# Re-timing of the seven-product RNN input pipeline from group pair 6 on: operand sums and splits, bank seeding, PSUM column tiling, and the SBUF re-layout of its result

A Trainium2 kernel in raw Bass, reviewed for correctness before it was run.

## The reference

~~~python
import numpy as np
import jax
import jax.numpy as jnp
def _softmax(x, axis=-1):
    return jax.nn.softmax(x, axis=axis)
def _gelu(x):
    return jax.nn.gelu(x, approximate=True)
def _silu(x):
    return jax.nn.silu(x)
def _sigmoid(x):
    return jax.nn.sigmoid(x)
def _layernorm(x, axis=-1, eps=1e-05):
    m = jnp.mean(x, axis=axis, keepdims=True)
    v = jnp.var(x, axis=axis, keepdims=True)
    return (x - m) / jnp.sqrt(v + eps)
def _scatter_add(tgt, idx, src, axis=0):
    return tgt.at[idx].add(src)
def _segment_sum(src, seg, n):
    return jax.ops.segment_sum(src, seg, n)
kernel_name = 'mk_cond_resid_d2_seqx_r2_a05498'
def setup_inputs(seed: int=0):
    np.random.seed(seed)
    _w = jnp.asarray
    def _rec_inputs():
        import jax
        import jax.numpy as jnp
        _rk = jax.random.key(seed)
        x = -0.000125 + 0.9999 * jax.random.normal(jax.random.fold_in(_rk, 1), (32, 128, 512), jnp.float32)
        _lenS = 128 - jax.random.randint(jax.random.fold_in(_rk, 7), (32,), 0, max(1, 128 // 4) + 1, jnp.int32)
        _lenS2 = 128 - jax.random.randint(jax.random.fold_in(_rk, 8), (32,), 0, max(1, 128 // 4) + 1, jnp.int32)
        cond_1024 = -0.00493535 + 1.00056 * jax.random.normal(jax.random.fold_in(_rk, 11), (32, 512), jnp.float32)
        return (x, cond_1024)
    x, cond_1024 = _rec_inputs()
    def _L0_cond_setup():
        import jax, jax.numpy as jnp
        import numpy as np
        N, T, D, H = (64, 256, 512, 512)
        key = jax.random.key(seed)
        k1, k2, k3, k4 = jax.random.split(key, 4)
        x = jax.random.normal(k1, (N, T, D), dtype=jnp.float32)
        h0 = jax.random.normal(k2, (N, H), dtype=jnp.float32)
        Wx = jax.random.normal(k3, (D, H), dtype=jnp.float32) / np.sqrt(D)
        Wh = jax.random.normal(k4, (H, H), dtype=jnp.float32) / np.sqrt(H)
        b = jnp.zeros((H,), dtype=jnp.float32)
        return {'x': x, 'h0': h0, 'Wx': Wx, 'Wh': Wh, 'b': b}
    _L0_cond_all = _L0_cond_setup()
    _L0_cond_in = {k: v for k, v in _L0_cond_all.items() if k in ('Wx', 'Wh', 'b')}
    del _L0_cond_all
    def _L1_cond_setup():
        import jax, jax.numpy as jnp
        import numpy as np
        import math
        N, T, D, H = (64, 256, 512, 512)
        key = jax.random.key(seed)
        k1, k2, k3, k4 = jax.random.split(key, 4)
        x = jax.random.normal(k1, (N, T, D), dtype=jnp.float32)
        h0 = jax.random.normal(k2, (N, H), dtype=jnp.float32)
        Wx = jax.random.normal(k3, (D, 4 * H), dtype=jnp.float32) / math.sqrt(D)
        Wh = jax.random.normal(k4, (H, 4 * H), dtype=jnp.float32) / math.sqrt(H)
        b = jnp.zeros((4 * H,), dtype=jnp.float32)
        return {'x': x, 'h0': h0, 'Wx': Wx, 'Wh': Wh, 'b': b}
    _L1_cond_all = _L1_cond_setup()
    _L1_cond_in = {k: v for k, v in _L1_cond_all.items() if k in ('Wx', 'Wh', 'b')}
    del _L1_cond_all
    return {'x': x, 'cond_1024': cond_1024, 'L0_cond_Wx': _L0_cond_in['Wx'], 'L0_cond_Wh': _L0_cond_in['Wh'], 'L0_cond_b': _L0_cond_in['b'], 'L1_cond_Wx': _L1_cond_in['Wx'], 'L1_cond_Wh': _L1_cond_in['Wh'], 'L1_cond_b': _L1_cond_in['b']}
def reference(x, cond_1024, L0_cond_Wx, L0_cond_Wh, L0_cond_b, L1_cond_Wx, L1_cond_Wh, L1_cond_b):
    import jax
    import jax.numpy as jnp
    def _L0_cond_ref(x, h0, Wx, Wh, b):
        import jax, jax.numpy as jnp
        import numpy as np
        N, T, D, H = (64, 256, 512, 512)
        xW = jnp.einsum('ntd,dh->nth', x, Wx) + b
        xW_t = jnp.swapaxes(xW, 0, 1)
        def step(prev_h, xw):
            next_h = jnp.tanh(prev_h @ Wh + xw)
            return (next_h, next_h)
        _, h_t = jax.lax.scan(step, h0, xW_t)
        return jnp.swapaxes(h_t, 0, 1)
    def _L1_cond_ref(x, h0, Wx, Wh, b):
        import jax, jax.numpy as jnp
        import numpy as np
        import math
        N, T, D, H = (64, 256, 512, 512)
        Hdim = h0.shape[1]
        xW = jnp.einsum('ntd,dg->ntg', x, Wx) + b
        def step(carry, xw_t):
            prev_h, prev_c = carry
            a = xw_t + prev_h @ Wh
            i = jax.nn.sigmoid(a[:, :Hdim])
            f = jax.nn.sigmoid(a[:, Hdim:2 * Hdim])
            o = jax.nn.sigmoid(a[:, 2 * Hdim:3 * Hdim])
            g = jnp.tanh(a[:, 3 * Hdim:])
            next_c = f * prev_c + i * g
            next_h = o * jnp.tanh(next_c)
            return ((next_h, next_c), next_h)
        c0 = jnp.zeros_like(h0)
        _, hs = jax.lax.scan(step, (h0, c0), jnp.swapaxes(xW, 0, 1))
        return jnp.swapaxes(hs, 0, 1)
    x = x + _L0_cond_ref(x, cond_1024, L0_cond_Wx, L0_cond_Wh, L0_cond_b)
    x = x + _L1_cond_ref(x, cond_1024, L1_cond_Wx, L1_cond_Wh, L1_cond_b)
    return x
_drawn_inputs = setup_inputs
def setup_inputs(seed=0):
    import zlib
    import numpy as np
    out = dict(_drawn_inputs(seed))
    spreads = {'L0_cond_b': (0.0, 0.1), 'L1_cond_b': (0.0, 0.295)}
    factors = {}
    for name, (base, spread) in spreads.items():
        noise = np.random.default_rng([zlib.crc32(name.encode()), seed]).standard_normal(out[name].shape)
        drawn = base * np.exp(spread * noise) if base else spread * noise
        out[name] = jnp.asarray(drawn.astype(out[name].dtype))
    for name, factor in factors.items():
        out[name] = (out[name] * factor).astype(out[name].dtype)
    return out
~~~

## The kernel before

This version passed the check below.

Parts that the change does not touch are left out, as marked.

~~~python
from contextlib import ExitStack
import concourse.bass as bass
from concourse import mybir
ALU = mybir.AluOpType
ACT = mybir.ActivationFunctionType
F32 = mybir.dt.float32
F16 = mybir.dt.float16
BF16 = mybir.dt.bfloat16
I32 = mybir.dt.int32
P = 128
TG = 4
DMA = 16
LAG = 7
NX = 8
N0 = 2
S1 = 6
G1 = S1 // TG
S2 = 20
G2 = S2 // TG
S3 = 120
R0 = 14
RG = R0 // TG
RS = R0 + 2
XQ = 6
GX = 2 * XQ
def rnn_lstm_kernel(nc, x, h0, WxR, WhR, bR, WxL, WhL, bL, out):
    B, T, D = x.shape
    H = WhR.shape[0]
    J = H // P
    G = WhL.shape[1] // H
    GH = G * H
    GU = G * P
    NG = T // TG
    assert D == H and B * J == P and TG * B == P and J == TG and GU == 512 and B == 32
    ctx = ExitStack()
    with ctx:
        def sb(name, shape, dt=F32):
            return ctx.enter_context(nc.sbuf_tensor(name, shape, dt))
        def bank(name):
            return ctx.enter_context(nc.psum_tensor(name, [P, 512], F32))
        def sem(name):
            return ctx.enter_context(nc.semaphore(name))
# ... lines 43 to 99 left out
        OF_H, OF_X = 0, 1
        X_PEAK = 7
        R_PEAK = 8 + NG
# ... lines 103 to 113 left out
        HALF = 2 * P
# ... lines 115 to 244 left out
        END = T + LAG
        EXCHANGE_R = 0
        EXCHANGE = {OF_H: 1, OF_X: 2}
        R_SCALE_AT = 1
        R_STEPS_AT = 2
        SCALE_AT = {OF_H: 5, OF_X: 9}
        ROW_SCALE_AT = 8
        BATCHES = [(G1, 3), (4, 4), (8, 4)] + [(g, 2) for g in range(GX, NG, 2)]
        BY_PRODUCT = 3
        BATCH_AT = [SCALE_AT[OF_X], 12] + [TG * g - 6 for g, _ in BATCHES[2:BY_PRODUCT]] + [TG * g - 15 for g, _ in BATCHES[BY_PRODUCT:]]
        PRODUCT_AT, TRANSFER_AT = BATCH_AT[1:BY_PRODUCT], BATCH_AT[BY_PRODUCT:]
        EXCHANGE_BEHIND = {BATCHES[i][0] - 6: i for i in range(BY_PRODUCT, len(BATCHES))}
        TURN_X_AT = {2: 1}
        TURN_X_AT.update({4 * g - 4: g for g in range(3, GX)})
        PEAK_AT = {4 * g - 19: [g] for g in range(8, NG)}
        W_LOW_AT = {6: [(OF_H, 0), (OF_H, 1)], 7: [(OF_H, 2), (OF_H, 3)], 9: [(OF_X, 0)], 10: [(OF_X, 1)], 11: [(OF_X, 3)]}
        W_LOW_LATE_AT = {10: [(OF_X, 2)]}
        R_LOW_AT = {5: OF_X, 13: OF_H}
        PEAK_ON_ACT_AT = {3: [1], 7: [2], 8: [3], 9: [4], 10: [5, 6, 7]}
        W_BOUND_AT = {1: [(OF_H, 0)], 2: [(OF_H, 1)], 3: [(OF_H, 2)], 4: [(OF_H, 3)], 6: [(OF_X, 0)], 7: [(OF_X, 1), (OF_X, 2)], 8: [(OF_X, 3)]}
        W_HIGH_AT = {5: [(OF_H, 0)], 6: [(OF_H, 1), (OF_H, 2)], 7: [(OF_H, 3)], 9: [(OF_X, 1), (OF_X, 2)], 10: [(OF_X, 3)]}
        W_HIGH_LATE_AT = {8: [(OF_X, 0)]}
        R_HIGH_AT = {5: OF_X, 11: OF_H}
        X16_AT = {12: RG}
        X16_AT.update({4 * g - 2: g for g in range(RG + 1, GX)})
        XW_AT = {27: (0, 1), 28: (2,), 29: (3, 4), 30: (5,), 31: (6, 7)}
        XW_HALVES_AT = {32: (0, 1), 33: (2, 3)}
        BIAS_X_AT = 30
        X_ORDER = (1, 5, 6, 2, 7, 3, 4)
        LAST_PRODUCTS = 8
        STEP_0_AT = {2: [0], 3: [1], 4: [2], 5: [3]}
        Y_SCALE_AT = {6: 0, 7: 1}
        Y_HALVES_AT = {11: G1}
        Y_HALVES_AT.update({4 * g + 4: g for g in range(G1 + 1, G2)})
        T_ORDER = (1, 3, 2, 4)
        T_MADE_AT = {14 + i: range(3 * i, min(32, 3 * i + 3)) for i in range(11)}
        T_HIGH_AT = {k: [(T_ORDER[i // 2], i % 2)] for i, k in enumerate((17, 18, 19, 21, 22, 23, 24, 25))}
        T_LOW_AT = T_HIGH_AT
        TURN_FIRST = range(R0, S2 + LAG - 1)
        CONST_AT = 23
        W_STEPS = 5
        X_STEPS = 4
        R_STEPS = 6
# ... lines 288 to 296 left out
        IN_PAIRS = S2 + LAG - 1
        LAST_PAIR = (T - S2) // 2 - 1
# ... lines 299 to 375 left out
        def load_x(eng, g):
            for j, src in enumerate(sliced_dram(x, g * TG)):
                eng.dma_start(xb[g % NX][quarter(j), :, :], src).then_inc(x_in[g % NX], DMA)
        @block.sync
        def _(sp):
# ... lines 381 to 400 left out
            def peaks_to_row(i):
                first, count = BATCHES[i]
                sp.wait_ge(x_peaked, first + count - G1)
                if i == BY_PRODUCT:
                    sp.wait_ge(t_split, 8)
                wait(sp, row_reduced, i - BY_PRODUCT)
                sp.dma_start(peak_row,
                             peaks[:, X_PEAK + first:X_PEAK + first + count]).then_inc(row_loaded, DMA)
            def peaks_to_all(i):
                n = i - BY_PRODUCT
                sp.wait_ge(row_reduced, n + 1)
                wait(sp, scale_step, X_STEPS * (i - 1) + 1 if n > 0 else 0)
                sp.dma_start(peak_wide[:, :], peak_largest.unsqueeze(1).broadcast_to([1, P, 1])).then_inc(wide_loaded, DMA)
            def spread_bias_x():
                sp.wait_ge(t_split, 4)
                sp.dma_start(bias_x, bR.rearrange("(o n) -> o n", o=1).broadcast_to([P, H])).then_inc(bias_x_loaded, DMA)
            def x_inputs(q, half):
                sp.wait_ge(x_out, 2 * (q - XQ) + half + 1)
                sp.wait_ge(xin_zeroed, 1)
                if q > XQ:
                    sp.wait_ge(r_seeded, seeds_of_r(8 * (q - 1) + 4 * half + 3))
                for t in range(TG):
                    for j in range(J):
                        sp.dma_start(xin[quarter(j), 4 * half + t, 0, :],
                                     x_wide[half][quarter(t), j * P:(j + 1) * P]).then_inc(xin_loaded[half], DMA)
            for g in range(NG - 1):
                if g == 3:
                    spread_bias_x()
                if g % 2 == 0 and XQ <= g // 2 + 1 < NG // 2:
                    x_inputs(g // 2 + 1, 1)
                if g % 2 == 1 and XQ <= (g + 3) // 2 < NG // 2:
                    x_inputs((g + 3) // 2, 0)
                if g in EXCHANGE_BEHIND:
                    peaks_to_row(EXCHANGE_BEHIND[g])
                    peaks_to_all(EXCHANGE_BEHIND[g])
                sp.wait_ge(out_done, TG * (g + 1))
                for j, dst in enumerate(sliced_dram(out, g * TG)):
                    sp.dma_start(dst, xb[g % NX][quarter(j), :, :]).then_inc(stored, DMA)
                if g + NX < NG:
                    sp.wait_ge(stored, DMA * J * (g + 1))
                    load_x(sp, g + NX)
            sp.wait_ge(out_done, T - 1)
            for j, dst in enumerate(sliced_dram(out, T - TG)):
                sp.dma_start(dst[:, 0:TG - 1, :], xb[(NG - 1) % NX][quarter(j), 0:TG - 1, :]).then_inc(stored, DMA)
            sp.wait_ge(out_done, T)
            for j in (0, 1):
# ... lines 447 to 450 left out
        def _(pool):
# ... lines 452 to 463 left out
            def add_y(r):
                g, t = group(r)
                if t == 0:
                    x_loaded(pool, g)
                    x_is_turned(pool, g)
                    wait(pool, x_peaked, g + 1 - G1)
                pool.wait_ge(rnn_h, r + 1)
                nc.gpsimd.tensor_tensor(xb[g % NX][:, t, :], xb[g % NX][:, t, :], h_r[r % 2][:, :], ALU.add).then_inc(y_done, 1)
# ... lines 472 to 533 left out
            def wxr_piece(i):
# ... lines 535 to 540 left out
                pool.wait_ge(xw_whole, J)
                wait(pool, xw_made, i - J)
                v = xw.rearrange("p (c k h n) -> p c k h n", c=2, k=2, h=2)
                out, a, b = {1: ((0, 0), (0, 1), (0, 0)), 3: ((0, 1), (1, 0), (0, 1)),
                             2: ((1, 0), (1, 0), (0, 0)), 4: ((1, 1), (1, 1), (1, 0))}[T_ORDER[i - J]]
                nc.gpsimd.tensor_tensor(v[:, out[0], :, out[1], :], v[:, a[0], :, a[1], :], v[:, b[0], :, b[1], :],
                                        ALU.subtract).then_inc(xw_made, 1)
            def bias_x_difference():
                pool.wait_ge(bias_x_loaded, DMA)
                nc.gpsimd.tensor_tensor(bias_x[:, HALF:2 * HALF], bias_x[:, HALF:2 * HALF], bias_x[:, 0:HALF],
                                        ALU.subtract).then_inc(bias_x_done, 1)
            def zeros_beside_xin():
                pool.wait_ge(xw_split, J)
                nc.gpsimd.memset(xin[:, :, :, :], 0.0).then_inc(xin_zeroed, 1)
            def x_sum(q, n):
                top, bottom = x_row(2 * q), x_row(2 * q + 1)
                done = 4 * (q - XQ)
                def block(i):
                    return x_sums[:, (i - 1) * HALF:i * HALF]
                if n == 1:
                    pool.wait_ge(xg_turned, 2 * (q - XQ) + 2)
                    wait(pool, xs_split, 4 * (q - XQ))
                else:
                    pool.wait_ge(xs_summed, done + (1, 3, 2).index(n) if n != 4 else done + 3)
                a, b, op = {1: (bottom[:, 0:HALF], bottom[:, HALF:2 * HALF], ALU.add),
                            3: (top[:, 0:HALF], bottom[:, 0:HALF], ALU.subtract),
                            2: (block(1), top[:, 0:HALF], ALU.subtract),
                            4: (top[:, HALF:2 * HALF], block(2), ALU.subtract)}[n]
                nc.gpsimd.tensor_tensor(block(n), a, b, op).then_inc(xs_summed, 1)
            for k in range(END):
                if k == T:
                    y_in_blocks(T - 2)
                if 0 <= k - LAG < T - 1:
                    add_out(k - LAG)
                if R0 <= k < RS:
                    add_bias_r16(k)
                for i in T_MADE_AT.get(k, []):
                    t_piece(i)
                if k == CONST_AT:
                    constants()
                if S2 <= k - 2 < T - 2 and k % 2 == 0:
                    y_in_blocks(k - 2)
                if k < T:
                    add_yT(k)
                    add_y(k)
                for i in XW_AT.get(k, []):
                    wxr_piece(i)
                if k == BIAS_X_AT:
                    bias_x_difference()
                if k == max(XW_HALVES_AT) + 1:
                    zeros_beside_xin()
                if ahead(k, 12) is not None:
                    x_sum(ahead(k, 12), 1)
                    x_sum(ahead(k, 12), 3)
                if ahead(k, 11) is not None:
                    x_sum(ahead(k, 11), 2)
                    x_sum(ahead(k, 11), 4)
        @block.scalar
        def _(act):
            act.dma_start(h0n[:, :], h0.rearrange("b (j u) -> j b u", j=J)).then_inc(s_h0, DMA)
            act.dma_start(bias_rows_r, bR.rearrange("(j u) -> j u", j=J)).then_inc(s_bias_r, DMA)
            act.dma_start(bias_rows_l.rearrange("j (g u) -> j g u", g=G),
                          bL.rearrange("(g j u) -> j g u", g=G, j=J)).then_inc(s_bias_l, DMA)
            act.wait_ge(ones_done, 1)
            nc.scalar.activation(table_first[:, :], ones[:, 0:1], ACT.Sigmoid)
            act.wait_ge(bias_mm, 1)
# ... lines 607 to 614 left out
            def x16_hi(g):
# ... lines 616 to 619 left out
                nc.scalar.activation(x16[0][g % 2][:, :, :], xT[g % 2][:, :, :, :].rearrange("p k t b -> p k (t b)"), ACT.Copy,
                                     scale=g_scale_r[:, OF_X, g:g + 1]).then_inc(x16_high, 1)
            def y_scale(g):
                first, end = N0 if g == 0 else 0, min(TG, S1 - TG * g)
# ... lines 624 to 637 left out
            def y_pair_hi(s):
# ... lines 639 to 642 left out
                act.wait_ge(t_split, 4)
                wait(act, pair_mm, (s - S2) // 2 - 3)
                nc.scalar.activation(y_pair(yS[0][g % 2], t), y_pair_f32(g, t), ACT.Copy,
                                     scale=g_scale[:, OF_X, g:g + 1]).then_inc(y_high, 1)
# ... lines 647 to 712 left out
            def other_half_out(r):
                g, t = group(r)
                act.wait_ge(rnn_mm, r + 1)
                wait(act, rnn_pre, r - 1 - R0)
                nc.scalar.activation(xr[r % 2][0:64, :], ps_r[r % 2][64:128, P:2 * P], ACT.Copy, scale=unscale_r[64:128, g:g + 1])
                nc.scalar.activation(xr[r % 2][64:128, :], ps_r[r % 2][0:64, P:2 * P], ACT.Copy,
# ... lines 719 to 725 left out
                g, t = group(r)
                act.wait_ge(rnn_pre, r - 1 - R0)
                group_scales(act, g)
                if r == RS:
                    act.wait_ge(bias_r_zeros, 1)
                nc.scalar.activation(ps_r[r % 2][:, 0:2 * P], bias_r_0[:, :], ACT.Copy,
                                     scale=g_inverses[:, 3, g:g + 1]).then_inc(r_seeded, 1)
            def seed_xin(r):
                act.wait_ge(rnn_pre, r - 1 - R0)
                act.wait_ge(xin_loaded[r % 8 // TG], DMA * J * TG * (r // 8 - XQ + 1))
                nc.scalar.activation(ps_r[r % 2][:, 0:2 * P], xin[:, r % 8, :, :].rearrange("p z u -> p (z u)"),
                                     ACT.Copy).then_inc(r_seeded, 1)
            def wxr_high(k):
                act.wait_ge(xw_made, 4)
                act.wait_ge(t_split, 8)
                chunk = slice(k * H, (k + 1) * H)
                nc.scalar.activation(tx[0][:, chunk], xw[:, chunk], ACT.Copy).then_inc(xw_high, 1)
            def x_rows_high(q):
                act.wait_ge(xg_turned, 2 * (q - XQ) + 2)
                group_scales(act, 2 * q)
                if q == XQ:
                    input_product_done(act, S2 - 1)
                    act.wait_ge(y_split, G2 - G1)
                else:
                    x_products_done(act, q - 1, 4)
                scale = g_scale_r[:, OF_X, 2 * q:2 * q + 1]
                nc.scalar.activation(xs_top[0], x_row(2 * q), ACT.Copy, scale=scale).then_inc(xs_high, 1)
                nc.scalar.activation(xs_22[0], x_row(2 * q + 1)[:, HALF:2 * HALF], ACT.Copy, scale=scale).then_inc(xs_high, 1)
            def x_sums_high(q, i):
                act.wait_ge(xs_summed, 4 * (q - XQ + 1))
                cols = slice(i * 2 * HALF, (i + 1) * 2 * HALF)
                nc.scalar.activation(xs_sums[0][:, cols], x_sums[:, cols], ACT.Copy,
                                     scale=g_scale_r[:, OF_X, 2 * q:2 * q + 1]).then_inc(xs_high, 1)
            def seed_xa(q):
                act.wait_ge(bias_x_done, 1)
                if q == XQ:
                    act.wait_ge(x_bank_written, 1)
                nc.scalar.activation(ps_x[0][:, 0:HALF], bias_x[:, 0:HALF], ACT.Copy,
                                     scale=g_inverses[:, 3, 2 * q:2 * q + 1]).then_inc(xa_seeded, 1)
# ... lines 765 to 767 left out
            def copy_xm1(q):
                x_products_done(act, q, 1)
                nc.scalar.activation(ps_x[0][:, HALF:2 * HALF], ps_x[0][:, 0:HALF], ACT.Copy).then_inc(xm1_copied, 1)
            def take_xm5(q):
                x_products_done(act, q, 5)
                wait(act, xd_sum, q - XQ)
                nc.scalar.activation(xm5_wide, ps_x[1][:, HALF:2 * HALF], ACT.Copy).then_inc(xm5_out, 1)
            def copy_xu2(q):
                x_products_done(act, q, 6)
                nc.scalar.activation(ps_x[1][:, 0:HALF], ps_x[0][:, HALF:2 * HALF], ACT.Copy).then_inc(xu2_copied, 1)
            def take_x(q, half):
                x_products_done(act, q, 4 if half else 3)
                wait(act, xin_loaded[half], DMA * J * TG * (q - XQ))
                nc.scalar.activation(x_wide[half], ps_x[half][:, :], ACT.Copy).then_inc(x_out, 1)
            def rnn_h_hi(r):
                g = (r + 1) // TG
                act.wait_ge(rnn_hT, r + 2)
                act.wait_ge(rnn_mm, r + 1)
                group_scales(act, g)
                nc.scalar.activation(hT_r_hi[:, :, :], hT_r[:, :, :], ACT.Copy, scale=g_scale_r[:, OF_H, g:g + 1]).then_inc(rnn_hi, 1)
            def seed_l(s):
                g, _ = group(s)
# ... lines 790 to 797 left out
            def gates_from_psum(s):
                act.wait_ge(lstm_mm, s + 1)
                wait(act, lstm_h, s)
                sums = ps_l[s % 4]
                nc.scalar.activation(gates[:, 0:2 * P], sums[:, 0:2 * P], ACT.Sigmoid, scale=unscale_l(s)).then_inc(lstm_act, 1)
# ... lines 803 to 815 left out
            def rnn_tanh(r):
                if r < R0:
                    act.wait_ge(rnn_mm, r + 1)
                else:
                    act.wait_ge(rnn_pre, r + 1 - R0)
                wait(act, y_done, r - 1)
                nc.scalar.activation(h_r[r % 2][:, :], ps_r[r % 2][:, 0:P] if r < R0 else pre_r[:, :], ACT.Tanh).then_inc(rnn_h, 1)
            for k in range(END):
# ... lines 824 to 885 left out
                    seed_a(pair_at(k + 1))
                if RS <= k + 2 < 8 * XQ:
                    seed_r(k + 2)
                if 8 * XQ <= k + 2 < T:
                    seed_xin(k + 2)
                if R0 - 1 <= k < T - 1:
                    rnn_h_hi(k)
                for i in XW_HALVES_AT.get(k, []):
                    wxr_high(i)
                if ahead(k, 10) is not None:
                    x_rows_high(ahead(k, 10))
                    seed_xa(ahead(k, 10))
                if ahead(k, 9) is not None:
                    copy_xm1(ahead(k, 9))
                    x_sums_high(ahead(k, 9), 0)
                    seed_xd(ahead(k, 9))
                if ahead(k, 8) is not None:
                    take_xm5(ahead(k, 8))
                    x_sums_high(ahead(k, 8), 1)
                if ahead(k, 7) is not None:
                    copy_xu2(ahead(k, 7))
                if ahead(k, 4) is not None:
                    take_x(ahead(k, 4), 0)
                if ahead(k, 3) is not None:
                    take_x(ahead(k, 3), 1)
                if k in Y_SCALE_AT:
# ... lines 912 to 929 left out
        def _(dve):
# ... lines 931 to 938 left out
            def turn_x(g):
# ... lines 940 to 946 left out
                nc.vector.transpose(xT[g % 2][:, :, :, :].rearrange("p k t b -> p t k b"),
                                    xb[g % NX][:, :, :].rearrange("p t (l k) -> p t k l", k=J)).then_inc(x_turned, 1)
            def turn_block(g):
                x_loaded(dve, g)
                if g - GX >= 5:
                    dve.wait_ge(yT_done, TG * (g - 4))
                elif g - GX >= 3:
                    dve.wait_ge(yT_done, TG * (g - 4))
                    dve.wait_ge(x16_split, g - 5 + 1 - RG)
                nc.vector.transpose(x_T(g).rearrange("p k t b -> p t k b"),
                                    xb[g % NX][:, :, :].rearrange("p t (l k) -> p t k l", k=J)).then_inc(xg_turned, 1)
            def wxr_low(k):
                dve.wait_ge(xw_high, k + 1)
                chunk = slice(k * H, (k + 1) * H)
                nc.vector.tensor_tensor(tx[1][:, chunk], xw[:, chunk], tx[0][:, chunk], ALU.subtract).then_inc(xw_split, 1)
            def x_rows_low(q):
                dve.wait_ge(xs_high, 4 * (q - XQ) + 2)
                scale = g_scale_r[:, OF_X, 2 * q:2 * q + 1]
                nc.vector.scalar_tensor_tensor(out=xs_top[1], in0=x_row(2 * q), scalar=scale, in1=xs_top[0],
                                               op0=ALU.mult, op1=ALU.subtract).then_inc(xs_split, 1)
                nc.vector.scalar_tensor_tensor(out=xs_22[1], in0=x_row(2 * q + 1)[:, HALF:2 * HALF], scalar=scale, in1=xs_22[0],
                                               op0=ALU.mult, op1=ALU.subtract).then_inc(xs_split, 1)
            def x_sums_low(q, i):
                dve.wait_ge(xs_high, 4 * (q - XQ) + 3 + i)
                cols = slice(i * 2 * HALF, (i + 1) * 2 * HALF)
                nc.vector.scalar_tensor_tensor(out=xs_sums[1][:, cols], in0=x_sums[:, cols],
                                               scalar=g_scale_r[:, OF_X, 2 * q:2 * q + 1], in1=xs_sums[0][:, cols],
                                               op0=ALU.mult, op1=ALU.subtract).then_inc(xs_split, 1)
            def add_xm5(q):
                dve.wait_ge(xm5_out, q - XQ + 1)
                dve.wait_ge(xu2_copied, q - XQ + 1)
                x_products_done(dve, q, 2)
                nc.vector.tensor_tensor(ps_x[0][:, HALF:2 * HALF], ps_x[0][:, HALF:2 * HALF], xm5_wide, ALU.add).then_inc(xb_sum, 1)
            def add_xu3(q):
                x_products_done(dve, q, 7)
                nc.vector.tensor_tensor(ps_x[1][:, HALF:2 * HALF], ps_x[1][:, 0:HALF], xm5_wide, ALU.add).then_inc(xd_sum, 1)
            def x16_lo(g):
                dve.wait_ge(x16_high, g - RG + 1)
                nc.vector.scalar_tensor_tensor(out=x16[1][g % 2][:, :, :],
                                               in0=xT[g % 2][:, :, :, :].rearrange("p k t b -> p k (t b)"),
                                               scalar=g_scale_r[:, OF_X, g:g + 1], in1=x16[0][g % 2][:, :, :],
                                               op0=ALU.mult, op1=ALU.subtract).then_inc(x16_split, 1)
            def peak_of_x(g):
                x_loaded(dve, g)
                if g == 8:
                    dve.wait_ge(x_peaked, g - G1)
                nc.vector.tensor_reduce(peaks[:, X_PEAK + g:X_PEAK + g + 1], xb[g % NX][:, :, :].rearrange("p t u -> p (t u)"),
                                        mybir.AxisListType.X, ALU.max, apply_absolute_value=True).then_inc(x_peaked, 1)
            def y_pair_lo(s):
                g, t = group(s)
                dve.wait_ge(y_high, y_splits(s))
                nc.vector.scalar_tensor_tensor(out=y_pair(yS[1][g % 2], t), in0=y_pair_f32(g, t), scalar=g_scale[:, OF_X, g:g + 1],
                                               in1=y_pair(yS[0][g % 2], t), op0=ALU.mult, op1=ALU.subtract).then_inc(y_split, 1)
            def y_lo(g):
                dve.wait_ge(y_high, g - G1 + 1)
                nc.vector.scalar_tensor_tensor(out=in_halves(y16[1][g % 2], g), in0=in_f32(g),
                                               scalar=g_scale[:, OF_X, g:g + 1], in1=in_halves(y16[0][g % 2], g),
                                               op0=ALU.mult, op1=ALU.subtract).then_inc(y_split, 1)
            def spread(exchange, n):
                dve.wait_ge(peaks_T, exchange + 1)
                nc.vector.tensor_reduce(peak_col[0:n, :], ps_pk[0:n, 0:P], mybir.AxisListType.X, ALU.max).then_inc(peaks_col, 1)
                dve.wait_ge(peaks_col, exchange + 1)
                if exchange == 0:
                    dve.wait_ge(ident_done, 1)
                nc.vector.tensor_scalar(peak_diag[0:n, 0:n], ident[0:n, 0:n], peak_col[0:n, :], None, ALU.mult).then_inc(peaks_diag, 1)
            def unit_and_products(first, inverse_h, inverse_x, scale, least, done, steps):
                unit = factors[:, first:first + 1]
                nc.vector.tensor_scalar(unit, inverse_h, inverse_x, least, ALU.max, ALU.mult).then_inc(done, 1)
                dve.wait_ge(done, steps + 1)
                nc.vector.tensor_scalar(factors[:, first + 1:first + 3], scale[:, :], unit, None, ALU.mult).then_inc(done, 1)
            def weight_scale(of):
                col, done = slice(of, of + 1), w_step[of]
# ... lines 1019 to 1134 left out
            def hidden(s):
# ... lines 1136 to 1159 left out
                else:
                    dve.wait_ge(lstm_h, n)
                    wait(dve, lstm_hT_lo, m - 1)
                    nc.vector.scalar_tensor_tensor(out=h_lo[:, :], in0=h_l[s % 2][:, :], scalar=factor, in1=h_hi[:, :],
                                                   op0=ALU.mult, op1=ALU.subtract).then_inc(lstm_lo, 1)
                    dve.wait_ge(lstm_lo, m)
                    nc.vector.transpose(hT_lo[:, :, :], by_chunk(h_lo[:, :])).then_inc(lstm_hT_lo, 1)
            def rnn_add_r16(r):
# ... lines 1168 to 1172 left out
                nc.vector.scalar_tensor_tensor(out=pre_r[:, :], in0=ps_r[r % 2][:, 0:P], scalar=unscale_r[:, g:g + 1],
                                               in1=xr[r % 2][:, :], op0=ALU.mult, op1=ALU.add).then_inc(rnn_pre, 1)
            def rnn_h_lo(r):
                g, n = (r + 1) // TG, r + 2 - R0
                dve.wait_ge(rnn_hi, n)
                nc.vector.scalar_tensor_tensor(out=hT_r_lo[:, :, :].rearrange("p k b -> p (k b)"),
                                               in0=hT_r[:, :, :].rearrange("p k b -> p (k b)"),
                                               scalar=g_scale_r[:, OF_H, g:g + 1],
                                               in1=hT_r_hi[:, :, :].rearrange("p k b -> p (k b)"),
                                               op0=ALU.mult, op1=ALU.subtract).then_inc(rnn_lo, 1)
            def rnn_turn(r):
                dve.wait_ge(rnn_h, r + 1)
                wait(dve, yT_done, r)
                nc.vector.transpose(hT_r[:, :, :], by_chunk(h_r[r % 2][:, :])).then_inc(rnn_hT, 1)
            turn_x(0)
            start_state()
            rnn_weight_peak()
            for k in range(END):
# ... lines 1191 to 1194 left out
                        spread(EXCHANGE_R, 2)
                    if k == R_SCALE_AT + 1:
                        rnn_weight_peaks()
                    if k == SCALE_AT[OF_H]:
                        spread(EXCHANGE[OF_H], J)
                        weight_scale(OF_H)
                    if k in TURN_X_AT:
                        turn_x(TURN_X_AT[k])
                if 0 <= k - LAG:
                    cell(k - LAG)
                    if k == LAG:
                        turn_x(2)
                    if R0 <= k < T:
                        rnn_h_lo(k - 1)
                    hidden(k - LAG)
                if k in PRODUCT_AT:
                    spread(exchange_x(BATCH_AT.index(k)), BATCHES[BATCH_AT.index(k)][1])
                if k - 1 in TRANSFER_AT:
                    reduce_row(BATCH_AT.index(k - 1))
                if k == SCALE_AT[OF_X]:
                    spread(EXCHANGE[OF_X], J + BATCHES[0][1])
                for of, chunk in W_LOW_AT.get(k, []):
# ... lines 1217 to 1234 left out
                    y_pair_lo(k - 3)
                if k in X16_AT:
                    x16_lo(X16_AT[k])
                if k == ROW_SCALE_AT:
                    weight_scale(OF_X)
                if LAG <= k < T and k not in TURN_FIRST:
                    rnn_turn(k)
                if k < T and pair_at(k - 1) is not None:
                    add_u3(pair_at(k - 1))
                if ahead(k, 13) is not None:
                    turn_block(2 * ahead(k, 13))
                if ahead(k, 12) is not None:
                    turn_block(2 * ahead(k, 12) + 1)
                for i in XW_HALVES_AT.get(k, []):
                    wxr_low(i)
                if ahead(k, 10) is not None:
                    x_rows_low(ahead(k, 10))
                if ahead(k, 9) is not None:
                    x_sums_low(ahead(k, 9), 0)
                if ahead(k, 8) is not None:
                    x_sums_low(ahead(k, 8), 1)
                if ahead(k, 6) is not None:
                    add_xm5(ahead(k, 6))
                if ahead(k, 5) is not None:
                    add_xu3(ahead(k, 5))
                if k == T:
                    y_pair_lo(T - 2)
                if k == T + 1:
                    add_m5(LAST_PAIR - 1)
                    add_u3(LAST_PAIR - 1)
                if k == T + 3:
                    add_m5(LAST_PAIR)
                    add_u3(LAST_PAIR)
                for of, chunk in W_LOW_LATE_AT.get(k, []):
# ... lines 1269 to 1287 left out
        def _(pe):
# ... lines 1289 to 1395 left out
            ALL = [(0, 0, 0), (0, 0, 1), (0, 1, 0), (0, 1, 1), (1, 0, 0), (1, 0, 1)]
# ... lines 1397 to 1431 left out
            def product_r(r):
# ... lines 1433 to 1435 left out
                if t == 0:
                    pe.wait_ge(x_turned, g + 1)
                wait(pe, r_seeded, r - 1)
                for k in range(J):
                    for j in range(J):
                        last = nc.tensor.matmul(ps_r[r % 2][quarter(j), 0:P], xT[g % 2][:, k, t, :],
                                                wr_raw[OF_X][:, k * H + j * P:k * H + (j + 1) * P], start=False, stop=False,
                                                skip_group_check=True)
                last.then_inc(x_mm, 1)
            def recurrent_r(r):
                if r == 0:
                    pe.wait_ge(s_wr[OF_H], DMA)
                pe.wait_ge(rnn_hT, r + 1)
                for k in range(J):
                    for j in range(J):
                        last = nc.tensor.matmul(ps_r[r % 2][quarter(j), 0:P], hT_r[:, k, :],
                                                wr_raw[OF_H][:, k * H + j * P:k * H + (j + 1) * P], start=False, stop=(k == J - 1),
                                                skip_group_check=True)
                last.then_inc(rnn_mm, 1)
            def quadrant_of_r16(w, chunk, c):
                return w[:, chunk * H:(chunk + 1) * H].rearrange("p (m c u) -> p c m u", m=2, c=2)[:, c, :, :]
            def x_block(q, n):
                done = 4 * (q - XQ)
                if n == 1:
                    pe.wait_ge(xs_split, done + 2)
                    pe.wait_ge(xa_seeded, q - XQ + 1)
                elif n == 5:
                    if q == XQ:
                        pe.wait_ge(xw_split, J)
                    pe.wait_ge(xs_split, done + 3)
                    pe.wait_ge(xd_seeded, q - XQ + 1)
                elif n == 6:
                    pe.wait_ge(xm1_copied, q - XQ + 1)
                elif n in (2, 7):
                    pe.wait_ge(xs_split, done + 4)
                    pe.wait_ge(xm5_out, q - XQ + 1)
                    pe.wait_ge(xu2_copied, q - XQ + 1)
                elif n == 3:
                    pe.wait_ge(xb_sum, q - XQ + 1)
                else:
                    pe.wait_ge(xd_sum, q - XQ + 1)
                out = {1: (0, 0), 2: (0, 0), 6: (0, 1), 3: (0, 1), 5: (1, 1), 7: (1, 0), 4: (1, 0)}[n]
                to = ps_x[out[0]][:, out[1] * HALF:(out[1] + 1) * HALF]
                x_home, x_at = {1: (xs_top, 0), 2: (xs_top, HALF), 4: (xs_22, 0), 5: (xs_sums, 0), 6: (xs_sums, HALF),
                                7: (xs_sums, 2 * HALF), 3: (xs_sums, 3 * HALF)}[n]
                w_home, w_row, w_at = {1: (wr[OF_X], 0, 0), 2: (wr[OF_X], 2, HALF), 3: (wr[OF_X], 2, 0), 5: (tx, 0, 0),
                                       7: (tx, 0, HALF), 6: (tx, 2, 0), 4: (tx, 2, HALF)}[n]
                for x_part, w_part in ((0, 0), (0, 1), (1, 0)):
                    for k in (0, 1):
                        first = (w_row + k) * H + w_at
                        last = nc.tensor.matmul(to, x_home[x_part][:, x_at + k * P:x_at + (k + 1) * P],
                                                w_home[w_part][:, first:first + HALF], start=False,
                                                stop=(x_part == 1 and k == 1), skip_group_check=True)
                last.then_inc(xp_mm, 1)
            def recurrent_r16(r):
                if r == R0:
                    pe.wait_ge(r_split, 6)
                if r >= 8 * XQ:
                    pe.wait_ge(r_seeded, seeds_of_r(r))
                pe.wait_ge(rnn_hi, r + 1 - R0)
                for h_part, w_part in ((0, 0), (0, 1), (1, 0)):
                    if h_part == 1:
                        pe.wait_ge(rnn_lo, r + 1 - R0)
                    for k in (0, 1):
                        for p in (0, 1):
                            for c in (0, 1):
                                last = nc.tensor.matmul(ps_r[r % 2][quarter(2 * p + c), 0:2 * P],
                                                        (hT_r_hi, hT_r_lo)[h_part][:, 2 * p + k, :],
                                                        quadrant_of_r16(wr[OF_H][w_part], 2 * p + k, c), start=False,
                                                        stop=(h_part == 1 and k == 1), skip_group_check=(r >= RS))
                last.then_inc(rnn_mm, 1)
            def product_r16(r):
                g, t = group(r)
# ... lines 1509 to 1516 left out
                for x_part, w_part in ((0, 0), (0, 1), (1, 0)):
                    for k in (0, 1):
                        for p in (0, 1):
                            for c in (0, 1):
                                last = nc.tensor.matmul(ps_r[r % 2][quarter(2 * p + c), 0:2 * P],
# ... lines 1522 to 1524 left out
                                                        skip_group_check=(r >= RS))
                last.then_inc(x_mm, 1)
            def turn_peaks(exchange, cols):
                nc.tensor.matmul(ps_pk[0:cols.stop - cols.start, 0:P], peaks[:, cols], ident[:, :], start=True,
                                 stop=True).then_inc(peaks_T, 1)
            def spread_peaks(exchange, n):
                if exchange == 0:
                    pe.wait_ge(ones_done, 1)
                pe.wait_ge(peaks_diag, exchange + 1)
                nc.tensor.matmul(ps_pk[:, P:P + n], ones[0:n, :], peak_diag[0:n, 0:n], start=True, stop=True).then_inc(peaks_all, 1)
            def next_product_r(r):
                if r < R0:
# ... lines 1537 to 1665 left out
_INS = ["x", "cond_1024", "L0_cond_Wx", "L0_cond_Wh", "L0_cond_b", "L1_cond_Wx", "L1_cond_Wh", "L1_cond_b"]
def kernel(**inputs):
# ... lines 1668 to 1672 left out
    for name in _INS:
        a = np.ascontiguousarray(inputs[name])
        arrays[f"in_{name}"] = a
        args.append(nc.dram_tensor(f"in_{name}", a.shape, mybir.dt.from_np(a.dtype), kind="ExternalInput").ap())
    shape = inputs["x"].shape
    out = nc.dram_tensor("out_0", shape, F32, kind="ExternalOutput").ap()
# ... lines 1679 to 1682 left out
~~~

## The change

The change shortens the recurrent critical path by spreading the Winograd-style input product over more steps. The top rows and first two sums are split first, and the lower-right block and last two sums later, each with its own semaphore count. Every product is issued as four 32-column tiles, one per time step. The result reaches `xin` in two DMAs per time step instead of four, using both column halves of quarters 0 and 1 and leaving quarters 2 and 3 zero. `rnn_h_lo` moves ahead of `cell` so that the next recurrent product can start sooner.

~~~diff
--- before.py
+++ after.py
@@ -419,11 +419,12 @@
                 sp.wait_ge(xin_zeroed, 1)
                 if q > XQ:
                     sp.wait_ge(r_seeded, seeds_of_r(8 * (q - 1) + 4 * half + 3))
                 for t in range(TG):
-                    for j in range(J):
-                        sp.dma_start(xin[quarter(j), 4 * half + t, 0, :],
-                                     x_wide[half][quarter(t), j * P:(j + 1) * P]).then_inc(xin_loaded[half], DMA)
+                    for c in (0, 1):
+                        sp.dma_start(xin[quarter(c), 4 * half + t, :, :],
+                                     x_wide[half][quarter(t), :].rearrange("b (m c u) -> b c m u", m=2, c=2)[:, c, :, :]
+                                     ).then_inc(xin_loaded[half], DMA)
             for g in range(NG - 1):
                 if g == 3:
                     spread_bias_x()
                 if g % 2 == 0 and XQ <= g // 2 + 1 < NG // 2:
@@ -559,10 +560,10 @@
                     return x_sums[:, (i - 1) * HALF:i * HALF]
                 if n == 1:
                     pool.wait_ge(xg_turned, 2 * (q - XQ) + 2)
                     wait(pool, xs_split, 4 * (q - XQ))
-                else:
-                    pool.wait_ge(xs_summed, done + (1, 3, 2).index(n) if n != 4 else done + 3)
+                elif n in (2, 4):
+                    pool.wait_ge(xs_summed, done + n - 1)
                 a, b, op = {1: (bottom[:, 0:HALF], bottom[:, HALF:2 * HALF], ALU.add),
                             3: (top[:, 0:HALF], bottom[:, 0:HALF], ALU.subtract),
                             2: (block(1), top[:, 0:HALF], ALU.subtract),
                             4: (top[:, HALF:2 * HALF], block(2), ALU.subtract)}[n]
@@ -579,8 +580,14 @@
                 if k == CONST_AT:
                     constants()
                 if S2 <= k - 2 < T - 2 and k % 2 == 0:
                     y_in_blocks(k - 2)
+                if ahead(k, 11) is not None:
+                    x_sum(ahead(k, 11), 1)
+                    x_sum(ahead(k, 11), 2)
+                if ahead(k, 9) is not None:
+                    x_sum(ahead(k, 9), 3)
+                    x_sum(ahead(k, 9), 4)
                 if k < T:
                     add_yT(k)
                     add_y(k)
                 for i in XW_AT.get(k, []):
@@ -588,14 +595,8 @@
                 if k == BIAS_X_AT:
                     bias_x_difference()
                 if k == max(XW_HALVES_AT) + 1:
                     zeros_beside_xin()
-                if ahead(k, 12) is not None:
-                    x_sum(ahead(k, 12), 1)
-                    x_sum(ahead(k, 12), 3)
-                if ahead(k, 11) is not None:
-                    x_sum(ahead(k, 11), 2)
-                    x_sum(ahead(k, 11), 4)
         @block.scalar
         def _(act):
             act.dma_start(h0n[:, :], h0.rearrange("b (j u) -> j b u", j=J)).then_inc(s_h0, DMA)
             act.dma_start(bias_rows_r, bR.rearrange("(j u) -> j u", j=J)).then_inc(s_bias_r, DMA)
@@ -731,29 +732,33 @@
                 nc.scalar.activation(ps_r[r % 2][:, 0:2 * P], bias_r_0[:, :], ACT.Copy,
                                      scale=g_inverses[:, 3, g:g + 1]).then_inc(r_seeded, 1)
             def seed_xin(r):
                 act.wait_ge(rnn_pre, r - 1 - R0)
-                act.wait_ge(xin_loaded[r % 8 // TG], DMA * J * TG * (r // 8 - XQ + 1))
+                act.wait_ge(xin_loaded[r % 8 // TG], DMA * 2 * TG * (r // 8 - XQ + 1))
                 nc.scalar.activation(ps_r[r % 2][:, 0:2 * P], xin[:, r % 8, :, :].rearrange("p z u -> p (z u)"),
                                      ACT.Copy).then_inc(r_seeded, 1)
             def wxr_high(k):
                 act.wait_ge(xw_made, 4)
                 act.wait_ge(t_split, 8)
                 chunk = slice(k * H, (k + 1) * H)
                 nc.scalar.activation(tx[0][:, chunk], xw[:, chunk], ACT.Copy).then_inc(xw_high, 1)
-            def x_rows_high(q):
+            def x_top_high(q):
                 act.wait_ge(xg_turned, 2 * (q - XQ) + 2)
                 group_scales(act, 2 * q)
                 if q == XQ:
                     input_product_done(act, S2 - 1)
                     act.wait_ge(y_split, G2 - G1)
                 else:
+                    x_products_done(act, q - 1, 2)
+                nc.scalar.activation(xs_top[0], x_row(2 * q), ACT.Copy,
+                                     scale=g_scale_r[:, OF_X, 2 * q:2 * q + 1]).then_inc(xs_high, 1)
+            def x_22_high(q):
+                if q > XQ:
                     x_products_done(act, q - 1, 4)
-                scale = g_scale_r[:, OF_X, 2 * q:2 * q + 1]
-                nc.scalar.activation(xs_top[0], x_row(2 * q), ACT.Copy, scale=scale).then_inc(xs_high, 1)
-                nc.scalar.activation(xs_22[0], x_row(2 * q + 1)[:, HALF:2 * HALF], ACT.Copy, scale=scale).then_inc(xs_high, 1)
+                nc.scalar.activation(xs_22[0], x_row(2 * q + 1)[:, HALF:2 * HALF], ACT.Copy,
+                                     scale=g_scale_r[:, OF_X, 2 * q:2 * q + 1]).then_inc(xs_high, 1)
             def x_sums_high(q, i):
-                act.wait_ge(xs_summed, 4 * (q - XQ + 1))
+                act.wait_ge(xs_summed, 4 * (q - XQ) + 2 + 2 * i)
                 cols = slice(i * 2 * HALF, (i + 1) * 2 * HALF)
                 nc.scalar.activation(xs_sums[0][:, cols], x_sums[:, cols], ACT.Copy,
                                      scale=g_scale_r[:, OF_X, 2 * q:2 * q + 1]).then_inc(xs_high, 1)
             def seed_xa(q):
@@ -776,9 +781,9 @@
                 x_products_done(act, q, 6)
                 nc.scalar.activation(ps_x[1][:, 0:HALF], ps_x[0][:, HALF:2 * HALF], ACT.Copy).then_inc(xu2_copied, 1)
             def take_x(q, half):
                 x_products_done(act, q, 4 if half else 3)
-                wait(act, xin_loaded[half], DMA * J * TG * (q - XQ))
+                wait(act, xin_loaded[half], DMA * 2 * TG * (q - XQ))
                 nc.scalar.activation(x_wide[half], ps_x[half][:, :], ACT.Copy).then_inc(x_out, 1)
             def rnn_h_hi(r):
                 g = (r + 1) // TG
                 act.wait_ge(rnn_hT, r + 2)
@@ -891,15 +896,17 @@
                 if R0 - 1 <= k < T - 1:
                     rnn_h_hi(k)
                 for i in XW_HALVES_AT.get(k, []):
                     wxr_high(i)
+                if ahead(k, 11) is not None:
+                    seed_xa(ahead(k, 11))
                 if ahead(k, 10) is not None:
-                    x_rows_high(ahead(k, 10))
-                    seed_xa(ahead(k, 10))
+                    x_top_high(ahead(k, 10))
+                    x_sums_high(ahead(k, 10), 0)
                 if ahead(k, 9) is not None:
                     copy_xm1(ahead(k, 9))
-                    x_sums_high(ahead(k, 9), 0)
                     seed_xd(ahead(k, 9))
+                    x_22_high(ahead(k, 9))
                 if ahead(k, 8) is not None:
                     take_xm5(ahead(k, 8))
                     x_sums_high(ahead(k, 8), 1)
                 if ahead(k, 7) is not None:
@@ -958,17 +965,19 @@
             def wxr_low(k):
                 dve.wait_ge(xw_high, k + 1)
                 chunk = slice(k * H, (k + 1) * H)
                 nc.vector.tensor_tensor(tx[1][:, chunk], xw[:, chunk], tx[0][:, chunk], ALU.subtract).then_inc(xw_split, 1)
-            def x_rows_low(q):
-                dve.wait_ge(xs_high, 4 * (q - XQ) + 2)
-                scale = g_scale_r[:, OF_X, 2 * q:2 * q + 1]
-                nc.vector.scalar_tensor_tensor(out=xs_top[1], in0=x_row(2 * q), scalar=scale, in1=xs_top[0],
-                                               op0=ALU.mult, op1=ALU.subtract).then_inc(xs_split, 1)
-                nc.vector.scalar_tensor_tensor(out=xs_22[1], in0=x_row(2 * q + 1)[:, HALF:2 * HALF], scalar=scale, in1=xs_22[0],
+            def x_top_low(q):
+                dve.wait_ge(xs_high, 4 * (q - XQ) + 1)
+                nc.vector.scalar_tensor_tensor(out=xs_top[1], in0=x_row(2 * q), scalar=g_scale_r[:, OF_X, 2 * q:2 * q + 1],
+                                               in1=xs_top[0], op0=ALU.mult, op1=ALU.subtract).then_inc(xs_split, 1)
+            def x_22_low(q):
+                dve.wait_ge(xs_high, 4 * (q - XQ) + 3)
+                nc.vector.scalar_tensor_tensor(out=xs_22[1], in0=x_row(2 * q + 1)[:, HALF:2 * HALF],
+                                               scalar=g_scale_r[:, OF_X, 2 * q:2 * q + 1], in1=xs_22[0],
                                                op0=ALU.mult, op1=ALU.subtract).then_inc(xs_split, 1)
             def x_sums_low(q, i):
-                dve.wait_ge(xs_high, 4 * (q - XQ) + 3 + i)
+                dve.wait_ge(xs_high, 4 * (q - XQ) + 2 + 2 * i)
                 cols = slice(i * 2 * HALF, (i + 1) * 2 * HALF)
                 nc.vector.scalar_tensor_tensor(out=xs_sums[1][:, cols], in0=x_sums[:, cols],
                                                scalar=g_scale_r[:, OF_X, 2 * q:2 * q + 1], in1=xs_sums[0][:, cols],
                                                op0=ALU.mult, op1=ALU.subtract).then_inc(xs_split, 1)
@@ -1200,12 +1209,14 @@
                         weight_scale(OF_H)
                     if k in TURN_X_AT:
                         turn_x(TURN_X_AT[k])
                 if 0 <= k - LAG:
+                    if 8 * XQ - 14 <= k < T:
+                        rnn_h_lo(k - 1)
                     cell(k - LAG)
                     if k == LAG:
                         turn_x(2)
-                    if R0 <= k < T:
+                    if R0 <= k < 8 * XQ - 14:
                         rnn_h_lo(k - 1)
                     hidden(k - LAG)
                 if k in PRODUCT_AT:
                     spread(exchange_x(BATCH_AT.index(k)), BATCHES[BATCH_AT.index(k)][1])
@@ -1240,24 +1251,24 @@
                 if LAG <= k < T and k not in TURN_FIRST:
                     rnn_turn(k)
                 if k < T and pair_at(k - 1) is not None:
                     add_u3(pair_at(k - 1))
-                if ahead(k, 13) is not None:
-                    turn_block(2 * ahead(k, 13))
+                if ahead(k, 14) is not None:
+                    turn_block(2 * ahead(k, 14))
                 if ahead(k, 12) is not None:
                     turn_block(2 * ahead(k, 12) + 1)
                 for i in XW_HALVES_AT.get(k, []):
                     wxr_low(i)
                 if ahead(k, 10) is not None:
-                    x_rows_low(ahead(k, 10))
-                if ahead(k, 9) is not None:
-                    x_sums_low(ahead(k, 9), 0)
+                    x_top_low(ahead(k, 10))
+                    x_sums_low(ahead(k, 10), 0)
                 if ahead(k, 8) is not None:
+                    x_22_low(ahead(k, 8))
                     x_sums_low(ahead(k, 8), 1)
                 if ahead(k, 6) is not None:
                     add_xm5(ahead(k, 6))
-                if ahead(k, 5) is not None:
-                    add_xu3(ahead(k, 5))
+                if ahead(k, 4) is not None:
+                    add_xu3(ahead(k, 4))
                 if k == T:
                     y_pair_lo(T - 2)
                 if k == T + 1:
                     add_m5(LAST_PAIR - 1)
@@ -1456,14 +1467,14 @@
                 return w[:, chunk * H:(chunk + 1) * H].rearrange("p (m c u) -> p c m u", m=2, c=2)[:, c, :, :]
             def x_block(q, n):
                 done = 4 * (q - XQ)
                 if n == 1:
-                    pe.wait_ge(xs_split, done + 2)
+                    pe.wait_ge(xs_split, done + 1)
                     pe.wait_ge(xa_seeded, q - XQ + 1)
                 elif n == 5:
                     if q == XQ:
                         pe.wait_ge(xw_split, J)
-                    pe.wait_ge(xs_split, done + 3)
+                    pe.wait_ge(xs_split, done + 2)
                     pe.wait_ge(xd_seeded, q - XQ + 1)
                 elif n == 6:
                     pe.wait_ge(xm1_copied, q - XQ + 1)
                 elif n in (2, 7):
@@ -1474,19 +1485,21 @@
                     pe.wait_ge(xb_sum, q - XQ + 1)
                 else:
                     pe.wait_ge(xd_sum, q - XQ + 1)
                 out = {1: (0, 0), 2: (0, 0), 6: (0, 1), 3: (0, 1), 5: (1, 1), 7: (1, 0), 4: (1, 0)}[n]
-                to = ps_x[out[0]][:, out[1] * HALF:(out[1] + 1) * HALF]
+                cols = slice(out[1] * HALF, (out[1] + 1) * HALF)
                 x_home, x_at = {1: (xs_top, 0), 2: (xs_top, HALF), 4: (xs_22, 0), 5: (xs_sums, 0), 6: (xs_sums, HALF),
                                 7: (xs_sums, 2 * HALF), 3: (xs_sums, 3 * HALF)}[n]
                 w_home, w_row, w_at = {1: (wr[OF_X], 0, 0), 2: (wr[OF_X], 2, HALF), 3: (wr[OF_X], 2, 0), 5: (tx, 0, 0),
                                        7: (tx, 0, HALF), 6: (tx, 2, 0), 4: (tx, 2, HALF)}[n]
                 for x_part, w_part in ((0, 0), (0, 1), (1, 0)):
                     for k in (0, 1):
                         first = (w_row + k) * H + w_at
-                        last = nc.tensor.matmul(to, x_home[x_part][:, x_at + k * P:x_at + (k + 1) * P],
-                                                w_home[w_part][:, first:first + HALF], start=False,
-                                                stop=(x_part == 1 and k == 1), skip_group_check=True)
+                        for t in range(TG):
+                            at = x_at + k * P + t * B
+                            last = nc.tensor.matmul(ps_x[out[0]][quarter(t), cols], x_home[x_part][:, at:at + B],
+                                                    w_home[w_part][:, first:first + HALF], start=False,
+                                                    stop=(x_part == 1 and k == 1), skip_group_check=True)
                 last.then_inc(xp_mm, 1)
             def recurrent_r16(r):
                 if r == R0:
                     pe.wait_ge(r_split, 6)
~~~

## The check

The check is the build for the chip, then a run in the instruction-level simulator with its race detector on. The run must end, and the outputs must be finite and agree with the reference within bounds. The ways it can end:

A. it passes
B. a data race: two accesses to the same memory (SBUF, PSUM or DRAM) that nothing orders, a PSUM bank conflict among them
C. a semaphore race: a wait that different increments can meet, or an increment or clear that is not ordered with a wait and can change what the wait sees
D. deadlock or hang: instructions wait on each other for ever, whether the build finds the cycle, the simulator stops, or the run times out
E. NaN or inf turns up in an output or on the way
F. wrong values: finite, but they differ from the reference by more than the check allows
G. a read of memory that was never written or still holds another tile's data, or an access out of bounds
H. the build refuses the kernel: no space, an operand or instruction that the hardware rules do not allow, or a check of the builder such as low-precision accumulation
I. the chip stops the program with an error

## The review, before the run

`ahead(k, n)` is not shown. It is read here as the pair q with 8q - n = k.

**`xin` layout.** The recurrence reads `ps_r[:, 0:P]` plus the other 64 partitions' `ps_r[.., P:2*P]`, through `other_half_out`. The new DMA puts output block j = 2m+c at quarter c, column half m. Half 0 lands on quarter c. Half 1 crosses from partitions 0-63 to 64-127, which is quarter 2+c. Both are correct. Quarters 2 and 3 must be zero, and `memset(xin[:, :, :, :], 0.0)` covers them. Nothing else shown writes them. The DMA shapes match: [32, 2, 128] on both sides.

**`xin_loaded`.** There are TG*2 = 8 DMAs per half. `seed_xin` and `take_x` both use `DMA * 2 * TG`, 128 per pair. Safe.

**`xs_summed`.** Pool now issues 1, 2, 3, 4. Sum 2 waits for done+1 and sum 4 for done+3. Sum 3 needs only the turned rows already waited for at sum 1. ACT waits for +2 and +4. Rewriting is guarded by `wait(pool, xs_split, 4 * (q - XQ))`. Safe.

**`xs_high` / `xs_split`.** ACT order is top, sums0, 22, sums1. DVE waits for +1, +2, +3, +4 in the same order. PE waits for +1 at block 1, +2 at block 5 and +4 at blocks 2 and 7. Block 4 reads `xs_22` after block 2's +4. Safe.

**Reuse of split operands.** Product order is 1, 5, 6, 2, 7, 3, 4. Waiting for product 2 of q-1 frees `xs_top` (blocks 1, 2) and the first half of `xs_sums` (5, 6). `x_22_high` waits for product 4, which frees `xs_22` and, before `x_sums_high(q, 1)`, the rest. Safe.

**Turned blocks.** Block 2q is turned at 8q-14 and, from q = 8 on, needs `yT_done` 8q-16. DVE has just passed `rnn_turn(8q-14)`, which needs 8q-14. ACT's reads of the older slot are covered through `xs_high`. Safe.

**Column tiles.** Each k chunk is laid out (t, b), so `at = x_at + k * P + t * B` selects the 32 rows of quarter t. The Trainium skill's PSUM page gives `has_written` per 32-partition quadrant and column. With `start=False` the sums still add to the seeds if the unchanged bank preparation covers all quadrants, as the old full-height matmul already needed. `product_r` uses the same form of output.

**`rnn_h_lo` before `cell`.** It waits for `rnn_h_hi(k-1)`, issued in ACT's trip k-1. Had ACT needed `cell(k-LAG)` before that, the old trip 8q-10 would already have locked, because DVE waited there for `x_rows_high`, which follows `rnn_h_hi`. No new cycle.

**`ps_x[0]`.** `seed_xa(q)` is now at 8q-11. `take_x(q-1, 0)` ran on the same engine at 8q-12 after product 3, the last write to that bank. `add_xu3` and product 4 use `ps_x[1]`. `seed_xd` at 8q-9 follows `take_x(q-1, 1)` at 8q-11, which waits for product 4. Safe.

**Least trusted: the scale read in `seed_xa`.** It reads `g_inverses[:, 3, 2 * q:2 * q + 1]`. `group_scales(act, 2 * q)` formerly ran first, in `x_rows_high`. It now runs one trip later, in `x_top_high`. Other ACT callers at 8q-11 reach only about group 2q-3, a different batch.

What remains is indirect. `rnn_h_hi(8q-11)` precedes `seed_xa` and waits for `rnn_hT` from `rnn_turn(8q-11)`. That increment follows everything earlier on DVE. `reduce_row` for this batch is at 8q-14, so a scale computed at 8q-13 or 8q-12 is ordered. The exact trip is not shown. If it falls after that turn, this is a race.

A smaller doubt is `x_bank_written`, now awaited at k = 37 instead of 38. If PE produces it late, ACT could block the loop. The peak spreads by product end at k = 27, so an early write is plausible.

`add_xu3` at 8q-4 still precedes the likely trip of block 4, 8q-3.

Chances: A 72%, B 12%, C 1%, D 6%, E 1%, F 4%, G 2%, H 1%, I 1%.

Forecast: A

## The result

The version failed with a data race.

~~~text
RaceCondition: Single-core race (core 0)
READ(g_inverses) without proper synchronization with prior op WRITE(g_inverses) which is DVE instruction #465, but this READ is only synchronized with DVE instructions through #463.
Prior Instruction I-7434 : DVE Reciprocal wait:S[scale_step]>=15 out=[dt.float32@g_inverses_set+12:[[192, 128], [32, 6], [1, 2]]] in=[dt.float32@g_products_set+12:[[192, 128], [32, 6], [1, 2]]]  update:S[scale_step]++1
Current Instruction I-3226 : ACT Activation wait:S[first_bank_of_x_blocks_written]>=1 out=[dt.float32@ps_pk_set:[[512, 128], [1, 256]]] in=[dt.float32@wxl_raw1_set+1536:[[2048, 128], [1, 256]], 0, dt.float32@g_inverses_set+108:[[192, 128], [1, 1]], 0] func=ActivationFunctionType.Copy  update:S[first_x_quarter_seeded]++1
Prior Instruction Traceback:
  File 
~~~

## The repair

A later version passed the same check. Against the failing version:

~~~diff
--- before.py
+++ after.py
@@ -891,23 +891,22 @@
                     seed_a(pair_at(k + 1))
                 if RS <= k + 2 < 8 * XQ:
                     seed_r(k + 2)
                 if 8 * XQ <= k + 2 < T:
                     seed_xin(k + 2)
                 if R0 - 1 <= k < T - 1:
                     rnn_h_hi(k)
                 for i in XW_HALVES_AT.get(k, []):
                     wxr_high(i)
-                if ahead(k, 11) is not None:
-                    seed_xa(ahead(k, 11))
                 if ahead(k, 10) is not None:
                     x_top_high(ahead(k, 10))
                     x_sums_high(ahead(k, 10), 0)
+                    seed_xa(ahead(k, 10))
                 if ahead(k, 9) is not None:
                     copy_xm1(ahead(k, 9))
                     seed_xd(ahead(k, 9))
                     x_22_high(ahead(k, 9))
                 if ahead(k, 8) is not None:
                     take_xm5(ahead(k, 8))
                     x_sums_high(ahead(k, 8), 1)
                 if ahead(k, 7) is not None:
                     copy_xu2(ahead(k, 7))
~~~

## Which parts matter

Each of these was run through the same check:

- only the part of the repair at lines 900 to 901 (from `if ahead(k, 11) is not None:`) of the failing version: deadlocked ("DeadlockException: Deadlock detected! / simulate(): machine quiescent with 43 timeline(s) still parked — deadlock: /   core 0 I-1115: parked on SemWait { wait: SyncWait { sync_type: semaphore, id: 174, ant_name: Some("rnn_h_turned"), wait_mode: sem_ge_imm, wait_value: Some(41), wait_reg: None }, receive_overhead_ns: 35 }")
- only the part of the repair at lines 905 to 905 (from `if ahead(k, 9) is not None:`) of the failing version: failed with a data race, as before

## Why

The fault is the call `if ahead(k, 11) is not None: seed_xa(ahead(k, 11))`, one trip before `x_top_high(ahead(k, 10))`. `seed_xa` reads `scale=g_inverses[:, 3, 2 * q:2 * q + 1]`, and no wait inside it concerns that scale. Its only printed waits are on `bias_x_done` and, for q == XQ, on `x_bank_written`.

Before the change, `x_rows_high(q)` ran first in the same ACT trip and called `group_scales(act, 2 * q)`. The change put that call into `x_top_high` and moved the seed ahead of it.

The message identifies the pair. The ACT instruction waits for `first_bank_of_x_blocks_written`, so it is the seed with q == XQ = 6. The row of `g_inverses_set` holds 192 = 6 * 32 elements, and 108 = 3 * 32 + 12 is `g_inverses[:, 3, 12]`. The DVE reciprocal writes columns 12 and 13 of all six rows, which is batch (12, 2), `BATCHES[3]`.

With `X_STEPS = 4`, that batch takes `scale_step` from 12 to 16. A wait for 15 followed by one increment is its last step. The read therefore uses the product of a step whose completion ACT had not awaited.

Reading `ahead(k, n)` as 8q - n = k, the seed for q = 6 stands in ACT's trip 37. The last printed ACT wait on DVE before it is in `rnn_h_hi(37)`: `act.wait_ge(rnn_hT, r + 2)`, met by `rnn_turn(37)`. DVE's `reduce_row` for this batch is in trip 34 (33 + 1). The inverses come some way after that, in lines left out.

The tool says that ACT was ordered only through DVE #463, while the reciprocal is #465. So the incidental order through the turn, or whatever reaches #463, stops short of the write. Nothing orders the read after it. Batch and seed keep the same distance (8q-14 and 8q-11) for every later q, so the same gap is likely there; the tool reported only the one for q = 6.

The repair deletes the call at 11 and puts `seed_xa(ahead(k, 10))` after `x_top_high` and `x_sums_high`. The seed again follows `group_scales(act, 2 * q)` on its own engine. This is an ordering cure, because the read moves behind a wait, as in the version that passed. It gives up only the early seed, and `x_block(q, 1)` also needs `xs_split` from the split made at 8q-10.

The two halves form one move. Adding only the new call left the early one in place, and the race came as before. Removing only the early call left no `seed_xa` at all. `x_block(q, 1)` on PE waits for `xa_seeded`, and no shown line would then increment it. The run deadlocked with 43 timelines parked, one of them on `rnn_h_turned` for 41.

The rest of the change stayed in the repaired version and passed: the column tiles, the two-DMA `xin` layout, the reordered sums and splits, and the earlier `rnn_h_lo`.

Two things stay open. The body of `group_scales` and the trip of the reciprocal are left out. Trip 38 also brings `rnn_h_hi(38)` with its wait on the next turn, so the evidence does not separate which of the two waits orders the repaired read. Keeping the early trip and calling `group_scales(act, 2 * q)` inside `seed_xa` was not run; it would make ACT wait earlier and would need its own deadlock check.

## On a chip

It can do harm on a chip: the Trainium skill's big-picture page says the engines run in parallel, meet only through semaphores, and that unsynchronised access to the same memory is a real hazard. If ACT ran ahead, the bias seed in `ps_x[0]` would be scaled by whatever the column held before, giving wrong values and no error. Whether the timing there would let ACT win is not shown.

## The review in hindsight

The review named the exact place, "the scale read in `seed_xa`", saw that `group_scales` now came one trip later, and wrote "If it falls after that turn, this is a race." It still forecast A with 72% and gave B 12%.

The step that went wrong is the weight put on "so a scale computed at 8q-13 or 8q-12 is ordered." Those trips were assumed. The real trip is in lines left out, so not knowing it is no fault; resting the forecast on the favourable case is.

Printed code hinted at the unfavourable one. `peaks_to_all` waits for `row_reduced`, which the review itself placed at 8q-14, and only then starts a DMA into `peak_wide`. The skill's DMA page gives a fixed cost of about 2 µs, so a scale one or two trips later could not be taken for granted; how long a trip lasts is not shown.

The neighbouring seed that reads `g_inverses[:, 3, g:g + 1]` calls `group_scales(act, g)` first. `seed_xa` had only its caller's order, and the diff removed it. An order that holds only through an unrelated `rnn_hT` wait did not close the suspicion.

## What to carry to other kernels

When a call moves earlier on its engine, list every operand it reads, per-partition scales included, and find the wait for each. A function without its own wait may have lived on a wait in the call that used to precede it. If the only remaining order is an unrelated semaphore whose position relative to the write cannot be shown, count the read as unordered. Compare sibling functions that read the same table: where one waits and one does not, look for the wait that covers the second.
